# A change to a kernel

A Trainium2 kernel in raw Bass. Each change is traced through the code before it is run; then its result is given, and at the end why.

## The inputs

From the reference program:

~~~python
kernel_name = 'mk_vit_tower_d4_tok_img1024_r4_1d1927'
~~~

The reference program's inputs, by name, type and shape:

~~~text
x: float32 [16, 3, 96, 96]
L0_tok_cls_token: float32 [1, 1, 256]
L0_tok_cls_pos_embedding: float32 [1, 1, 256]
L0_tok_ln1_g: float32 [768]
L0_tok_ln1_b: float32 [768]
L0_tok_W: float32 [768, 256]
L0_tok_bias: float32 [256]
L0_tok_ln2_g: float32 [256]
L0_tok_ln2_b: float32 [256]
L0_attn_Wq: float32 [256, 256]
L0_attn_bq: float32 [256]
L0_attn_Wk: float32 [256, 256]
L0_attn_bk: float32 [256]
L0_attn_Wv: float32 [256, 256]
L0_attn_bv: float32 [256]
L0_attn_Wo: float32 [256, 256]
L0_attn_bo: float32 [256]
L0_attn_Weq: float32 [256, 256]
L0_attn_beq: float32 [256]
L0_attn_Wek: float32 [256, 256]
L0_attn_bek: float32 [256]
L0_attn_amp_w: float32 [16, 256]
L0_attn_amp_b: float32 [16]
L0_attn_ph_w: float32 [16, 256]
L0_attn_ph_b: float32 [16]
L0_attn_mix_w: float32 [16, 16, 16]
L0_attn_mix_b: float32 [16, 16]
L0_attn_ln_g: float32 [256]
L0_attn_ln_b: float32 [256]
L0_ffn_router_weight: float32 [16, 256]
L0_ffn_router_bias: float32 [16]
L0_ffn_gate_up_proj: float32 [16, 256, 512]
L0_ffn_gate_up_bias: float32 [16, 512]
L0_ffn_down_proj: float32 [16, 256, 256]
L0_ffn_down_bias: float32 [16, 256]
L1_attn_wq: float32 [2, 256, 128]
L1_attn_wk: float32 [2, 256, 128]
L1_attn_wv: float32 [2, 256, 128]
L1_attn_wo: float32 [2, 128, 256]
L1_ffn_Wr: float32 [256, 8]
L1_ffn_W1: float32 [8, 256, 352]
L1_ffn_W2: float32 [8, 256, 352]
L1_ffn_W3: float32 [8, 352, 256]
L2_attn_Wq: float32 [256, 256]
L2_attn_bq: float32 [256]
L2_attn_Wk: float32 [256, 256]
L2_attn_bk: float32 [256]
L2_attn_Wv: float32 [256, 256]
L2_attn_bv: float32 [256]
L2_attn_Wo: float32 [256, 256]
L2_attn_bo: float32 [256]
L2_ffn_w_ln1: float32 [256]
L2_ffn_w_ln2: float32 [256]
L2_ffn_W_kvd: float32 [256, 64]
L2_ffn_W_qd: float32 [256, 64]
L2_ffn_W_ku: float32 [64, 128]
L2_ffn_W_qu: float32 [64, 128]
L2_ffn_W_vu: float32 [64, 256]
L2_ffn_W_ropeq: float32 [64, 128]
L2_ffn_W_ropek: float32 [256, 128]
L2_ffn_W_o: float32 [256, 256]
L2_ffn_Wg_s: float32 [256, 256]
L2_ffn_Wu_s: float32 [256, 256]
L2_ffn_Wd_s: float32 [256, 256]
L2_ffn_Wg_r: float32 [7, 256, 256]
L2_ffn_Wu_r: float32 [7, 256, 256]
L2_ffn_Wd_r: float32 [7, 256, 256]
L2_ffn_W_router: float32 [256, 7]
L2_ffn_routing_bias: float32 [7]
L3_attn_in_proj_weight: float32 [768, 256]
L3_attn_in_proj_bias: float32 [768]
L3_attn_out_proj_weight: float32 [256, 256]
L3_attn_out_proj_bias: float32 [256]
L3_ffn_router_w: float32 [8, 256]
L3_ffn_w1: float32 [8, 256, 1024]
L3_ffn_w2: float32 [8, 1024, 256]
~~~

## The kernel

This version passes the check below. Parts that the changes do not touch are left out, as marked.

~~~python
from contextlib import ExitStack
import numpy as np
import concourse.bass as bass
from concourse import mybir
F32 = mybir.dt.float32
F32R = mybir.dt.float32r
U32 = mybir.dt.uint32
ALU = mybir.AluOpType
ACT = mybir.ActivationFunctionType
AX = mybir.AxisListType
P = 128
IMAGES, SEQ, D = 16, 37, 256
# ... lines 13 to 16 left out
PADDED = TILES * P
LAST = TOKENS - (TILES - 1) * P
HALF = TOKENS // 2
Q_COLS = PADDED + 64
KT = D // P
PK = PATCH_DIM // P
HEADS, HD = 16, 16
HPT = P // HD
# ... lines 25 to 52 left out
WEIGHT_FROM, WEIGHT_COLS = offsets([p for parts in WEIGHTS.values() for p in parts])
WEIGHT_AT, FIRST_COLS = offsets(WEIGHTS["tok"] + WEIGHTS["l0"])
# ... lines 55 to 76 left out
def constants():
# ... lines 78 to 93 left out
    sparse = np.zeros((SEQ, SEQ), f)
    for r in range(SEQ):
        sparse[r, r] = 1
# ... lines 97 to 173 left out
def build(nc, a, out):
    with ExitStack() as ctx:
# ... lines 176 to 190 left out
        ps = ctx.enter_context(nc.psum_tensor("ps", [P, 8, 512], F32))
# ... lines 192 to 196 left out
        xn = sb("xn", [P, TILES, D])
# ... lines 198 to 200 left out
        def weight(name, k=KT):
            at, width = WEIGHT_AT[name]
            return w_sb[:, at:at + width].rearrange("p (k n) -> p k n", k=k)
# ... lines 204 to 206 left out
        def row(name, n=None):
            at, width = ROW_AT[name]
            return row_sb[:, at:at + (n or width)]
        def const(name):
            at, width = CONST_AT[name]
            return const_sb[:, at:at + width]
# ... lines 213 to 218 left out
        def stay_awake(pe, count, bank=1):
            for _ in range(count):
                pe.matmul(ps[:, bank, 0:P], ident, ident, start=True, stop=True)
# ... lines 222 to 259 left out
        def latents_of(w):
            def follow(pe, t):
                if t == 0:
                    pe.wait_ge(loaded["mla"], 16)
                for k in range(KT):
                    pe.matmul(ps[:, 4 + t // 4, (t % 4) * P:(t % 4 + 1) * P], w[:, k, :], x_fm[:, k, t * P:(t + 1) * P],
                              start=(k == 0), stop=(k == KT - 1))
            return follow
        def norm_parts(src, dst, rms=False, scale=None, follow=None):
# ... lines 269 to 299 left out
            def tensor(pe):
# ... lines 301 to 310 left out
                stay_awake(pe, 5)
# ... lines 312 to 321 left out
            def scalar(act):
                for t in range(TILES):
                    act.wait_ge(norm["turned"], TILES * n + t + 1)
                    c = slice(t * P, (t + 1) * P)
                    if scale is None:
# ... lines 327 to 329 left out
                    for k in range(KT):
                        mv = act.activation(x_fm[:, k, c], ps[:, t % 4, k * P:(k + 1) * P], ACT.Copy, scale=col(scale, k))
                    mv.then_inc(norm["copied"], 1)
            return vector, gpsimd, tensor, scalar
        def load(sp, layer):
            parts = WEIGHTS[layer]
            to, at = WEIGHT_AT[parts[0][0]][0], WEIGHT_FROM[parts[0][0]][0]
            width = sum(WEIGHT_FROM[parts[-1][0]]) - at
            sp.dma_start(w_sb[:, to:to + width], a["weights"][:, at:at + width]).then_inc(loaded[layer], 16)
# ... lines 339 to 342 left out
        def fetch(sp, name, width, e, u):
            sp.dma_start(expert_w[0][:, u, 0:width], a[name][bass.ds(e, 1), :, :].rearrange("e p n -> p (e n)"))\
                .then_inc(s_w[u], 16)
        def tokens():
            with ExitStack() as st:
# ... lines 348 to 359 left out
                vector, gpsimd, tensor, scalar = norm_parts(h, xn, follow=values_of("l0", value_terms("l0_v")))
                ON_ACT = 4
                tok_w = weight("tok_w", PK)
# ... lines 363 to 373 left out
                with nc.Block() as block:
                    @block.sync
                    def _(sp):
                        sp.dma_start(w_sb[:, w_at:w_at + half_w], a["weights"][:, w_from:w_from + half_w])\
                            .then_inc(loaded["tok"], 16)
                        for t in range(TILES):
                            patches(sp, t, t % 2 == 0)
                        sp.wait_ge(s_pat[3], 16)
                        sp.wait_ge(s_fm[3], 16)
                        load(sp, "l0")
                        sp.dma_start(row_sb[:, FIRST_ROW:], a["rows"][:, FIRST_ROW:]
                                     .broadcast_to([P, ROW_COLS - FIRST_ROW])).then_inc(loaded["rows"], 16)
                        sp.wait_ge(loaded["l0"], 16)
                        load(sp, "l1")
                    @block.scalar
                    def _(act):
# ... lines 390 to 407 left out
                        for k in range(ON_ACT):
                            act.activation(tok_ws[:, k, :], tok_w[:, k, :], ACT.Copy, scale=col("ln1_g", k))\
# ... lines 410 to 418 left out
                    def _(pool):
# ... lines 420 to 435 left out
                        pool.tensor_tensor(row("cls"), row("cls"), row("cls_pos"), ALU.add).then_inc(s_cls, 1)
# ... lines 437 to 440 left out
                        for g, (t0, t1) in enumerate(GROUPS):
# ... lines 442 to 445 left out
                            group_power(pool, stat_bufs["affine"], GROUPS[g], False, s_rstd2)
                            pool.wait_ge(s_rstd2, 2 * g + 1)
                            r = stat_bufs["affine"][3][:, t0:t1]
# ... lines 449 to 451 left out
                    def _(pe):
# ... lines 453 to 469 left out
                        stay_awake(pe, 6, 2)
# ... lines 471 to 491 left out
                        stay_awake(pe, 14)
                        tensor(pe)
                    @block.vector
                    def _(dve):
                        link, signal, wait, count = ordered(dve, s_chain)
                        _, mv, ve, _ = stat_bufs["norm"]
                        stats2, mv2, ve2, r2 = stat_bufs["affine"]
                        def fix(t):
                            if t == 0:
                                dve.wait_ge(s_cls, 1)
                            link(dve.tensor_scalar(fixed[:, t, :], row("ln2_b"), const("is_patch")[:, t:t + 1], None,
                                                   ALU.mult))
                            dve.scalar_tensor_tensor(out=fixed[:, t, :], in0=row("cls"), scalar=const("is_cls")[:, t:t + 1],
                                                     in1=fixed[:, t, :], op0=ALU.mult, op1=ALU.add).then_inc(s_fix, 1)
                        def first(g):
# ... lines 507 to 516 left out
                            for t in range(t0, t1):
                                signal(dve.scalar_tensor_tensor(out=h[:, t, :], in0=z[t], scalar=mv2[:, t, 0:1],
                                                                in1=row("ln2_g"), op0=ALU.subtract, op1=ALU.mult))
# ... lines 520 to 543 left out
        def affine_first(dve, link, signal, wait, x, s_mm, s_var, gain, value, g):
            bufs = stat_bufs["affine"]
# ... lines 546 to 579 left out
        def attend(tag, placed, later, ctx_fm, q_fm, k_fm, eq_fm=None, ek_fm=None, mask=None, mask_op=None, scale=1.0, then=None):
            second = eq_fm is not None
            NMM = 2 if second else 1
            SETS = 1 if second else 2
# ... lines 584 to 589 left out
            v_bd, _, s_placed, _, place = placed
            with ExitStack() as st:
                k_bd = sb(f"{tag}_k_bd", [P, IMAGES, NMM, KT, QUAD, SEQ], where=st)
                if second:
# ... lines 594 to 599 left out
                e_sc = sb(f"{tag}_e_sc", [P, HEADS, SEQ], where=st) if second else None
# ... lines 601 to 603 left out
                p_left = sb(f"{tag}_p_left", [P, BLOCKS, IMAGES * STRIDE], where=st)
                recip = sb(f"{tag}_recip", [P, 2, HEADS], where=st)
                ctx_tm = sb(f"{tag}_ctx_tm", [P, 2, HEADS, HD], where=st)
                s_kbd, s_kbd_v, s_scores, s_read, s_soft, s_shift, s_probs, s_pt, s_pfm, s_av, s_ctx, s_ct, s_ctfm, s_norm, \
                    s_pad, s_end, s_clear_p, s_none, s_left, s_kbd_a = (sem(f"{tag}_{n}", st) for n in (
                        "kbd", "kbd_v", "scores", "read", "soft", "shift", "probs", "pt", "pfm", "av", "ctx", "ct", "ctfm",
# ... lines 610 to 617 stand in the diff
                by_pool = [builds(n)[ON_DVE[n]:] for n in range(BUNCH)]
                def bunch(n):
                    return n if n < REST else n - 1
                def made(parts, n):
                    return sum(len(p) for p in parts[0:n + 1])
                def bank(n, m):
                    return 2 * m if second else 2 * (n % 2)
                def keys(eng, b, m):
                    src = (k_fm, ek_fm)[m][:, :, b * SEQ:(b + 1) * SEQ]
                    return eng.tensor_tensor(k_bd[:, b, m, :, :, :],
                                             spread(src, "p k (o j) -> p k o j", [P, KT, QUAD, SEQ], o=1), hm, ALU.mult)
                def act_keys(act, n, m):
                    src = (k_fm, ek_fm)[m][:, :, 4 * n * SEQ:4 * (n + 1) * SEQ].rearrange("p k (b j) -> p b k j", j=SEQ)
                    for o in range(QUAD):
                        act.activation(k_bd[:, 4 * n:4 * n + 4, m, :, o, :], src, ACT.Copy,
                                       scale=const("headmask4")[:, o:o + 1]).then_inc(s_kbd_a, 1)
# ... lines 634 to 640 left out
                with nc.Block() as block:
                    @block.sync
                    def _(sp):
                        place(sp, later)
                        if then is not None:
                            then(sp)
                    @block.gpsimd
                    def _(pool):
                        for n in range(BUNCH):
                            for b, m in by_pool[n]:
                                keys(pool, b, m).then_inc(s_kbd, 1)
                            if n == 0:
                                pool.memset(probs[:, :, HEADS * SEQ:], 0.0).then_inc(s_pad, 1)
                        pool.memset(p_left[:, :, :], 0.0).then_inc(s_clear_p, 1)
                        pool.memset(ctx_fm[:, :, TOKENS:], 0.0).then_inc(s_end, 1)
# ... lines 656 to 668 stand in the diff
                                act.wait_ge(s_pt, e + 1)
                                if e >= 2 and e != REST:
                                    act.wait_ge(s_av, e - 1)
                                if e == REST:
                                    act.wait_ge(s_clear_p, 1)
                                for b0, b1 in ((0, 4), (4, BLOCKS)):
# ... lines 675 to 683 left out
                            if 0 <= n - 3:
# ... lines 685 to 687 left out
                                if e != REST:
                                    dst = ctx_fm[:, :, 4 * bunch(e) * SEQ:4 * (bunch(e) + 1) * SEQ]
# ... lines 690 to 692 left out
                                else:
                                    dst = ctx_fm[:, :, 0:TOKENS].rearrange("p k (b j) -> p k b j", j=SEQ)[:, :, :, WIDE:SEQ]
                                    act.activation(dst, src.rearrange("p (k b r) -> p k b r", k=KT, b=IMAGES)[:, :, :, 0:LEFT],
                                                   ACT.Copy).then_inc(s_ctfm, 1)
                            if n < STEPS:
# ... lines 698 to 700 left out
                                act.activation(probs[:, n % 2, 0:HEADS * SEQ],
                                               shifted[:, n % 2, :, :].rearrange("p h j -> p (h j)"),
                                               ACT.Exp, scale=scale).then_inc(s_probs, 1)
                    @block.tensor
                    def _(pe):
# ... lines 706 to 717 left out
                        def contexts(e):
                            pe.wait_ge(s_ctx, e + 1)
                            if e >= 1:
                                pe.wait_ge(s_ctfm, e)
                            for k in range(KT):
                                mm = pe.transpose(ps[:, 7, k * P:(k + 1) * P],
# ... lines 724 to 732 stand in the diff
                                    if (bunch(n), NMM - 1) in by_act:
                                        pe.wait_ge(s_kbd_a, QUAD * (by_act.index((bunch(n), NMM - 1)) + 1))
                                else:
                                    pe.wait_ge(s_kbd, made(by_pool, BUNCH - 1))
                                    pe.wait_ge(s_kbd_a, QUAD * len(by_act))
                                    pe.wait_ge(s_left, NMM)
# ... lines 739 to 754 left out
                                mm.then_inc(s_scores, 1)
                            if n == STEPS:
                                pe.wait_ge(s_read, STEPS)
                                pe.wait_ge(s_pfm, 2 * REST + 2)
                                rest_values(range(0, BLOCKS // 2))
                            if 0 <= n - 1 < STEPS:
# ... lines 761 to 769 stand in the diff
                                mm.then_inc(s_pt, 1)
                            if n == STEPS:
                                rest_values(range(BLOCKS // 2, BLOCKS)).then_inc(s_av, 1)
                            if 0 <= n - 3 < REST:
                                contexts(n - 3)
                            if 0 <= n - 2 < STEPS and n - 2 != REST:
                                e = n - 2
# ... lines 777 to 791 left out
                        stay_awake(pe, 3)
                        contexts(STEPS - 1)
                        stay_awake(pe, 4)
                    @block.vector
                    def _(dve):
# ... lines 797 to 806 left out
                        for n in range(STEPS + 2):
                            if n < STEPS:
                                u = n % 2
                                own_mask = mask[:, SEQ:] if n == REST else mask[:, 0:SEQ]
# ... lines 811 to 813 left out
                                if n >= 2:
                                    dve.wait_ge(s_probs, n - 1)
                                if second:
# ... lines 817 to 819 left out
                                else:
                                    dve.tensor_tensor(raw, scores(n, 0), mask4, mask_op).then_inc(s_read, 1)
# ... lines 822 to 839 left out
        def project(tag, layer, jobs, v_terms, v_bias=None, v_tm=None, pads=(), between=None, prepare=None, then=None, layers=(), made=True):
# ... lines 841 to 849 left out
            with ExitStack() as st:
# ... lines 851 to 859 left out
                with nc.Block() as block:
                    @block.tensor
                    def _(pe):
# ... lines 863 to 884 left out
                        if rot:
                            pe.wait_ge(s_vout, TILES)
                            stay_awake(pe, 4 if swap is False else 14, 7)
                    @block.vector
                    def _(dve):
# ... lines 890 to 912 left out
                        for i, ((_, _, dst, bias, _, _), half) in enumerate(units):
# ... lines 914 to 930 left out
                            elif slot % 2:
                                dve.wait_ge(s_unit, i + 1)
                                dst, src = dst[:, c0:c0 + HALF], ps[:, slot, 0:HALF]
                                if bias is None:
                                    dve.tensor_copy(dst, src).then_inc(s_free[slot], 1)
                                else:
                                    dve.tensor_scalar(dst, src, bias, None, ALU.add).then_inc(s_free[slot], 1)
                            other_stage("dve", dve, i)
                    @block.scalar
                    def _(act):
                        if not rot:
                            for i, ((_, _, dst, bias, _, _), half) in enumerate(units):
                                slot, c0 = i % slots, half * HALF
                                if slot % 2 == 0:
                                    act.wait_ge(s_unit, i + 1)
                                    act.activation(dst[:, c0:c0 + HALF], ps[:, slot, 0:HALF], ACT.Identity,
                                                   bias=0.0 if bias is None else bias).then_inc(s_free[slot], 1)
                                other_stage("act", act, i)
                        if swap:
                            for i in range(len(units)):
                                slot = i % slots
                                act.wait_ge(s_t, i + 1)
                                if i >= 2:
                                    act.wait_ge(s_free[(i - 2) % slots], (i - 2) // slots + 1)
                                for low, high in ((0, 64), (64, 0)):
                                    act.activation(swapped[low:low + 64, i % 2, :], ps[high:high + 64, slot, 0:HALF],
                                                   ACT.Copy).then_inc(s_swap, 1)
                    @block.gpsimd
                    def _(pool):
                        for p in pads:
                            pool.memset(p, 0.0).then_inc(s_pads, 1)
                        if prepare is not None:
                            prepare(pool)
                        if rot:
                            for i, ((_, _, dst, _, _, _), half) in enumerate(units[:-1]):
                                c0 = half * HALF
                                pool.wait_ge(s_t, i + 1)
                                pool.wait_ge(s_free[i % slots], i // slots + 1)
                                pool.tensor_tensor(dst[:, c0:c0 + HALF], t1[:, i % RING, :], t2[:, i % RING, :],
                                                   ALU.add).then_inc(s_sum, 1)
                        for i in range(len(units)):
                            other_stage("pool", pool, i)
                    @block.sync
                    def _(sp):
                        if own_v:
                            for t in range(TILES):
                                sp.wait_ge(s_vout, t + 1)
                                sp.dma_start(v_dram[t * P:(t + 1) * P, :], v_tm[:, t, :]).then_inc(s_vd, 16)
                            sp.wait_ge(s_vd, 16 * TILES)
                        other_stage("sp", sp, 0)
                        if then is not None:
                            then(sp)
                        for name in layers:
                            load(sp, name)
        def plain(w_name, dst, bias=None):
            w = weight(w_name)
            return [([(w[:, k, m * P:(m + 1) * P], x_fm[:, k, :]) for k in range(KT)], None, dst[:, m, :],
# ... lines 988 to 1000 stand in the diff
                            for k in range(KT):
                                mm = pe.matmul(ps[:, 4 + t // 2, (t % 2) * D:(t % 2 + 1) * D],
                                               ctx_fm[:, k, t * P:(t + 1) * P],
                                               weight(w_name)[:, k, :], start=(k == 0), stop=(k == KT - 1))
                            if t % 2 or t == TILES - 1:
                                mm.then_inc(s_mm, 1)
                        if two:
                            stay_awake(pe, 26)
                        tensor(pe)
                    @block.scalar
                    def _(act):
                        scalar(act)
                    @block.gpsimd
                    def _(pool):
                        if bias is not None:
                            for t in range(TILES):
                                pool.tensor_tensor(target[:, t, :], target[:, t, :], bias, ALU.add)\
                                    .then_inc(s_bias, 1)
                        if affine is not None:
                            for t in range(TILES):
                                pool.tensor_tensor(h[:, t, :], h[:, t, :], affine[1], ALU.add).then_inc(s_off, 1)
                        if two:
                            for g, tiles in enumerate(GROUPS):
                                pool.wait_ge(s_var, g + 1)
                                group_power(pool, stat_bufs["affine"], tiles, False, s_rstd)
                        gpsimd(pool)
                    @block.vector
                    def _(dve):
                        link, signal, wait, count = ordered(dve, s_add)
                        def value(t):
                            if bias is not None:
                                dve.wait_ge(s_bias, t + 1)
                            return dve.tensor_tensor(target[:, t, :], ps[:, 4 + t // 2, (t % 2) * D:(t % 2 + 1) * D],
                                                     target[:, t, :], ALU.add)
                        def ready(dve, g):
# ... lines 1036 to 1039 left out
                            else:
# ... lines 1041 to 1044 left out
                                _, mv, _, r = stat_bufs["affine"]
                                if affine is not None:
                                    dve.wait_ge(s_off, TILES)
                                for t in range(*GROUPS[g]):
                                    if affine is not None:
                                        signal(dve.scalar_tensor_tensor(
                                            out=h[:, t, :], in0=target[:, t, :], scalar=r[:, t:t + 1],
                                            in1=h[:, t, :], op0=ALU.mult, op1=ALU.add))
                                    else:
                                        signal(dve.tensor_scalar(to[:, t, :], target[:, t, :], mv[:, t, 0:1],
                                                                 r[:, t:t + 1], ALU.subtract, ALU.mult))
                            wait()
                        def first(g):
                            affine_first(dve, link, signal, wait, target, s_mm, s_var,
                                         None if affine is None else affine[0], value, g)
# ... lines 1060 to 1062 left out
        def mix_values(st, v_fm, v_tm):
# ... lines 1064 to 1075 left out
            def tensor(pe, i):
                if i == 3:
                    for t in range(TILES):
                        for k in range(KT):
                            mm = pe.matmul(ps[:, 4, t * 32:(t + 1) * 32], x_fm[:, k, t * P:(t + 1) * P],
                                           weight("l0_ampph")[:, k, :], start=(k == 0), stop=(k == KT - 1))
                    mm.then_inc(s_ap, 1)
                t = i - FIRST
                if 0 <= t < TILES:
                    if t >= 3:
                        pe.wait_ge(s_sup, t - 2)
                    for k in range(KT):
                        mm = pe.matmul(ps[:, 5 + t % 3, k * D:(k + 1) * D], v_fm[:, k, t * P:(t + 1) * P],
                                       weight("l0_mix")[:, k, :], start=True, stop=True)
                    mm.then_inc(s_mm, 1)
            def scalar(act, i):
                if i == 4:
# ... lines 1093 to 1096 left out
                    act.activation(sn[:, :, :], ph[:, :, :], ACT.Sin, scale=PI).then_inc(s_act, 1)
                    act.activation(hs[:, :, :], ph[:, :, :], ACT.Sin, scale=PI / 2).then_inc(s_act, 1)
            def vector(dve, i):
                if i == 3:
# ... lines 1101 to 1103 left out
                    link(dve.tensor_tensor(
                        ap_[:, :, :], ps[:, 4, 0:TILES * 32].rearrange("p (t n) -> p t n", t=TILES),
                        spread(row("l0_ampphb"), "p (a n) -> p a n", [P, TILES, 32], a=1), ALU.add))
# ... lines 1107 to 1117 left out
                if 0 <= t < TILES:
# ... lines 1119 to 1123 left out
                    link(dve.tensor_tensor(bank, bank, row("l0_mixb"), ALU.add))
# ... lines 1125 to 1145 left out
        def attend_wide(replica, ctx_fm, q_fm, k_fm, scale):
            pairs = IMAGES // 2
            units = pairs * KT
            with ExitStack() as st:
# ... lines 1150 to 1155 left out
                s_scores, s_chain, s_probs, s_pt, s_pfm, s_av, s_ctx, s_ct, s_ctfm, s_total = (
                    sem(f"l1_{n}", st) for n in ("scores", "chain", "probs", "pt", "pfm", "av", "ctx",
                                                 "ct", "ctfm", "total"))
                with nc.Block() as block:
                    @block.tensor
                    def _(pe):
                        for q in range(2):
                            for p in range(4 * q, 4 * q + 4):
                                for hd in range(KT):
                                    for s in range(2):
                                        c = (2 * p + s) * SEQ
                                        mm = pe.matmul(
                                            ps[64 * s:64 * s + 64, q, ((p % 4) * 2 + hd) * SEQ:((p % 4) * 2 + hd + 1) * SEQ],
                                            q_fm[:, hd, c:c + 64], k_fm[:, hd, c:c + SEQ], start=True, stop=True)
                            mm.then_inc(s_scores, 1)
                        for b in range(4):
                            if b in (0, 2):
                                stay_awake(pe, 3, 7)
                            pe.wait_ge(s_probs, b // 2 + 1)
# ... lines 1175 to 1199 left out
                        stay_awake(pe, 5, 6)
                    @block.vector
                    def _(dve):
                        link, signal, wait, count = ordered(dve, s_chain)
                        for q in range(2):
                            dve.wait_ge(s_scores, q + 1)
                            sc = ps[:, q, 0:8 * SEQ].rearrange("p (n j) -> p n j", j=SEQ)
                            link(dve.tensor_tensor(sc, sc, spread(const("causal")[:, 2 * SEQ:], "p (a j) -> p a j",
                                                                        [P, 8, SEQ], a=1), ALU.add))
                            link(dve.tensor_reduce(top[:, q, :], sc, AX.X, ALU.max))
                            signal(dve.tensor_tensor(shifted[:, q, :, :], sc,
                                                           spread(top[:, q, :], "p (n o) -> p n o", [P, 8, SEQ], o=1),
                                                           ALU.subtract))
                        for q in range(2):
                            dve.wait_ge(s_probs, q + 1)
                            signal(dve.tensor_reduce(total[:, 8 * q:8 * q + 8], shifted[:, q, :, :], AX.X, ALU.add))
                        wait()
                        link(dve.reciprocal(total[:, :], total[:, :]))
                        for b in range(4):
                            dve.wait_ge(s_av, b + 1)
                            dve.tensor_tensor(
                                ctx_tm[0:PAIR, 2 * b:2 * b + 2, :].rearrange("p a (h d) -> p (a h) d", h=KT),
                                ps[0:PAIR, (6 + b) % 8, :].rearrange("p (n d) -> p n d", n=4),
                                spread(total[0:PAIR, 4 * b:4 * b + 4], "p (n o) -> p n o", [PAIR, 4, P], o=1),
                                ALU.mult).then_inc(s_ctx, 1)
                    @block.scalar
                    def _(act):
                        for q in range(2):
                            act.wait_ge(s_chain, 3 * (q + 1))
                            act.activation(shifted[:, q, :, :], shifted[:, q, :, :], ACT.Exp, scale=scale)\
                                .then_inc(s_probs, 1)
                        for b in range(4):
                            act.wait_ge(s_pt, b + 1)
                            act.activation(p_fm[0:SEQ, 4 * b:4 * b + 4, :],
                                           ps[0:SEQ, 2 + b, :].rearrange("p (n r) -> p n r", n=4)[:, :, 0:PAIR],
                                           ACT.Copy).then_inc(s_pfm, 1)
                        for b in range(4):
                            act.wait_ge(s_ct, b + 1)
                            for p in range(2):
                                src = ps[:, 2 + b, p * 2 * P:(p + 1) * 2 * P].rearrange("p (k s j) -> p k s j", k=KT, s=2)
                                c = (2 * b + p) * 2 * SEQ
                                act.activation(ctx_fm[:, :, c:c + 2 * SEQ].rearrange("p k (s j) -> p k s j", s=2),
                                               src[:, :, :, 0:SEQ], ACT.Copy).then_inc(s_ctfm, 1)
        def placed_across(where):
# ... lines 1244 to 1247 left out
            ON_DVE, PIECE = 24, 2
            s_placed = [sem(f"l3a_placed{i}", where) for i in range(len(parts))]
            def clear(pool):
                pool.memset(v_bd[:, 0:8, :, :, 0:HD], 0.0).then_inc(s_clear, 1)
                pool.memset(v_bd[:, 8:ON_DVE, :, :, 0:HD], 0.0).then_inc(s_clear, 1)
# ... lines 1253 to 1255 left out
            def clear_piece(dve, i):
                b0 = ON_DVE + i * PIECE
                dve.memset(v_bd[:, b0:b0 + PIECE, :, :, 0:HD], 0.0).then_inc(s_clear_v, 1)
            def place(sp, which):
                src = v_dram[0:TOKENS, :].rearrange("(s b) (k h d) -> s b k h d", b=SEQ, k=KT, h=HPT)
                for part in which:
                    b0, b1 = parts[part]
                    sp.wait_ge(s_clear, min(part + 1, 2))
                    if part == 2:
                        sp.wait_ge(s_clear_v, (4 * groups - ON_DVE) // PIECE)
# ... lines 1266 to 1270 left out
        def attend_across(placed, ctx_fm, q_fm, k_fm, scale):
# ... lines 1272 to 1274 left out
            v_bd, s_clear, s_placed, _, place, _, s_clear_v = placed
            with ExitStack() as st:
# ... lines 1277 to 1284 left out
                s_stage, s_kbd, s_kbd_v, s_scores, s_shift, s_probs, s_pt, s_pfm, s_av, s_ctx, \
# ... lines 1286 to 1292 left out
                def block_diagonal(eng, n, u, c):
                    src = k_fm[:, :, bass.ds(n * 4 + c, TOKENS)]
                    src = src.rearrange("p k (s b) -> p k b s", b=SEQ)[:, :, 0:1, :]
                    return eng.tensor_tensor(k_bd[:, u, c, :, :, :], src.broadcast_to([P, KT, HPT, S]), hm, ALU.mult)
                with nc.Block() as block:
                    @block.sync
                    def _(sp):
                        place(sp, (1, 2))
                        fetch_l3(sp)
                    @block.gpsimd
                    def _(pool):
                        def step(n, u, r, has):
                            if not has(n):
                                return
                            if has(n - 2):
                                pool.wait_ge(s_scores, n - 1)
                            for c in range(AT_FIRST if isinstance(n, int) and n == 0 else ON_POOL):
                                block_diagonal(pool, n, u, c).then_inc(s_kbd, 1)
                        pipeline(pool, groups, 0, step)
                    @block.scalar
                    def _(act):
                        act.preload_act_table(ACT.Exp)
                        act.sem_inc(s_ctfm, 1)
                        def stage(n, u):
                            act.activation(q_st[:, u, :, :, 0:S], positions(q_fm, n), ACT.Copy).then_inc(s_stage, 1)
                        def step(n, u, r, has):
# ... lines 1319 to 1335 left out
                            if has(n):
                                act.wait_ge(s_shift, n + 1)
                                act.activation(probs[:, u, :], shifted[:, u, :, :].rearrange("p h j -> p (h j)"),
                                               ACT.Exp, scale=scale).then_inc(s_probs, 1)
                        pipeline(act, groups, 2, step)
                    @block.tensor
                    def _(pe):
                        def step(n, u, r, has):
                            v = 1 - u
                            if has(n - 1):
                                pe.wait_ge(s_probs, n)
# ... lines 1347 to 1429 left out
                    def _(act):
                        act.activation(lat[:, 0:512], ps[:, 4, 0:512], ACT.Copy).then_inc(s_cp, 1)
                    @block.vector
                    def _(dve):
                        dve.tensor_copy(lat[:, 512:TOKENS], ps[:, 5, 0:TOKENS - 512]).then_inc(s_cp, 1)
                    @block.gpsimd
                    def _(pool):
                        pool.memset(lat[:, TOKENS:], 0.0).then_inc(s_cp, 1)
# ... lines 1438 to 1450 left out
        def tiled_experts(tag, w_in, E, top, widths, router, bias=None, clipped=False, down_b=None,
# ... lines 1452 to 1466 left out
            with ExitStack() as st:
# ... lines 1468 to 1545 left out
                with nc.Block() as block:
# ... lines 1547 to 1731 left out
                    def _(act):
# ... lines 1733 to 1746 left out
                        def copy_x(n):
# ... lines 1748 to 1754 left out
                            for k in range(KT):
                                act.activation(xg_fm[:, n % 2, k, :], ps[:, 2 + n % 2, k * P:(k + 1) * P], ACT.Copy,
                                               scale=col(x_scale, k)).then_inc(s_xfm, 1)
                        if dense is None:
                            copy_x(0)
                        for n in range(S + NT + 1):
# ... lines 1761 to 1763 left out
                            if n < NT and clipped:
# ... lines 1765 to 1770 left out
                                for m in range(MT):
                                    c = bias_at + MT + m
                                    act.activation(up_sb[:, n % 2, m * P:(m + 1) * P], ps[:, 1, m * P:(m + 1) * P],
                                                   ACT.Identity, bias=ring[:, n % RING, c:c + 1]).then_inc(s_upb, 1)
# ... lines 1775 to 2018 left out
        def column_experts(tag, held, w_in, E, top, H, R, gu_by, dn_by, after, ahead=(), bias=None, dense=None, source=None,
# ... lines 2020 to 2036 left out
            with ExitStack() as st:
# ... lines 2038 to 2123 left out
                with nc.Block() as block:
                    @block.sync
                    def _(sp):
                        sp.dma_start(x_dram.rearrange("(t p) d -> p t d", p=P), source[:, :, :]).then_inc(s_xd, 16)
                        for name in ahead:
                            load(sp, name)
                        sp.wait_ge(s_expert, 1)
                        for n in range(NS if mine["sp"][0] else 0):
                            if n >= 2:
                                sp.wait_ge(s_up, S + n - 1)
                            for c in mine["sp"][0]:
                                e = held_by(sp, n, c)
                                sp.dma_start(own_gu[:, c - 1, n % 2, :],
                                             a[w_in][bass.ds(e + first, 1), :, 0:GU].rearrange("e p n -> p (e n)"))\
                                    .then_inc(s_gu[c][n % 2], 16)
                        bring_back(sp, range(0, TILES, 2))
# ... lines 2140 to 2175 left out
                    def _(pe):
# ... lines 2177 to 2213 left out
                        for n in range(N + 2):
                            r = n - S
                            if n < N:
# ... lines 2217 to 2221 left out
                                for which, (_, wide, s_made, s_free) in enumerate(parts):
                                    if n >= 2:
                                        pe.wait_ge(s_free, n - 1)
                                    to = made_at(n, which)
# ... lines 2226 to 2289 left out
                    def _(act):
# ... lines 2291 to 2303 left out
                        def copy_x(n):
# ... lines 2305 to 2311 left out
                            for k in range(KT if S else 0):
                                act.activation(xg_fm[:, n % 2, k, :], src[:, k * P:(k + 1) * P], ACT.Copy,
                                               scale=col(x_scale, k)).then_inc(s_xfm, 1)
# ... lines 2315 to 2504 left out
        def chunked_experts():
# ... lines 2506 to 2516 left out
            with ExitStack() as st:
# ... lines 2518 to 2544 left out
                s_mm, s_chain, s_tables, s_zero, s_chosen, s_cnt, s_in, s_marks, s_hits, s_sums, s_rows, s_to, s_xd, s_e, s_idx = (
                    sem(f"l3r_{n}", st) for n in ("mm", "chain", "tables", "zero", "chosen", "cnt", "in", "marks", "hits",
                                                  "sums", "rows", "to", "xd", "e", "idx"))
# ... lines 2548 to 2569 left out
                with nc.Block() as block:
                    @block.sync
                    def _(sp):
                        def fetch_expert(n):
                            w, s_here, _ = w_slot(n)
                            sp.dma_start(w[:, 0:width], a["l3_experts"][n, :, :]).then_inc(s_here, 16)
                        sp.dma_start(x_dram.rearrange("(t p) d -> p t d", p=P), xn[:, :, :]).then_inc(s_xd, 16)
                        for n in range(2, E):
                            if n >= RING:
                                sp.wait_ge(s_down, 2 * (n - RING + 1))
                            fetch_expert(n)
                        finish(sp, range(0, TILES, 2))
                        sp.wait_ge(s_out, 16 * TILES)
                    @block.tensor
                    def _(pe):
                        stay_awake(pe, 12)
# ... lines 2586 to 2595 left out
                        stay_awake(pe, 16)
# ... lines 2597 to 2605 left out
                        stay_awake(pe, 10)
# ... lines 2607 to 2655 left out
                        stay_awake(pe, 28)
# ... lines 2657 to 2664 left out
                    def _(act):
                        for i, table in enumerate(("before", "ones")):
                            act.activation(tables[:, i, :], const(table), ACT.Copy).then_inc(s_tables, 1)
                        act.wait_ge(s_idx, 1)
                        act.activation(share[:, 1, :], share[:, 1, :], ACT.Exp).then_inc(s_e, 1)
                        act.preload_act_table(ACT.Gelu)
                        for e in range(E):
                            for j in range(MT // 2):
                                act.wait_ge(s_up, e * 4 + j + 1)
                                if e >= 2 and j == 0:
                                    act.wait_ge(s_down, 2 * (e - 1))
                                act.activation(hid[:, e % 2, 2 * j:2 * j + 2, :].rearrange("p i c -> p (i c)"),
                                               ps[:, 1 + j, 0:2 * CHUNK], ACT.Gelu).then_inc(s_hid, 1)
                        finish(act, range(1, TILES, 2))
                    @block.vector
                    def _(dve):
# ... lines 2681 to 2684 left out
                        rank = ranks("l3", st, link, signal, dve, lg[:, :, :], E)
# ... lines 2686 to 2811 left out
        def fetch_l3(sp):
            for u in range(2):
                fetch(sp, "l3_experts", l3_width, u, u)
        tokens()
        with ExitStack() as st:
            q_fm, eq_fm, ek_fm = (sb(f"l0_{n}", [P, KT, Q_COLS], where=st) for n in ("q_fm", "eq_fm", "ek_fm"))
            k_fm = sb("l0_k_fm", [P, KT, PADDED], where=st)
            placed = placed_values("l0a", st)
            with ExitStack() as st2:
# ... lines 2821 to 2823 left out
                project("l0p", "l0", plain("l0_v", v_fm, "l0_bv") + plain("l0_q", q_fm, "l0_bq")
                        + plain("l0_k", k_fm, "l0_bk") + plain("l0_eq", eq_fm, "l0_beq")
                        + plain("l0_ek", ek_fm, "l0_bek"), value_terms("l0_v"), row("l0_bv"), v_tm,
                        pads=(q_fm[:, :, TOKENS:], eq_fm[:, :, TOKENS:], ek_fm[:, :, TOKENS:], v_fm[:, :, TOKENS:]), between=mixing,
                        prepare=placed[3])
            ctx_fm = sb("l0_ctx_fm", [P, KT, PADDED], where=st)
            attend("l0a", placed, range(HEADS), ctx_fm, q_fm, k_fm, eq_fm, ek_fm, mask=const("decay"), scale=0.25)
            project_out("l0o", ctx_fm, "l0_o", row("l0_bo"), xn, (h, xn, False, None, logits_of(weight("l0_router"))), affine=(row("l0_ln_g"), row("l0_ln_b")))
        at = WEIGHT_AT["l0_down_b"][0]
        tiled_experts("l0e", "l0_experts", L0_E, L0_TOP, (P, P), weight("l0_router"), row("l0_rb"), clipped=True,
                      down_b=w_sb[0:L0_E, at:at + D], after="l1")
        recycle()
        with ExitStack() as st1:
# ... lines 2837 to 2841 left out
            with ExitStack() as st:
                q_fm, k_fm, ctx_fm = (sb(f"l1_{n}", [P, KT, PADDED], where=st) for n in ("q_fm", "k_fm", "ctx_fm"))
                jobs = []
                for w, dst in (("l1_q", q_fm), ("l1_k", k_fm)):
                    for terms, _, d, _, _, _ in plain(w, dst):
                        jobs.append((terms, "swap", d, None, const("cos1"), const("sin1")))
                v_img, s_vimg = sb("l1_v_img", [P, IMAGES, D], where=st), sem("l1_vimg", st)
                project("l1p", "l1", jobs, value_terms("l1_v"), pads=(q_fm[:, :, TOKENS:], ctx_fm[:, :, TOKENS:]),
                        then=bring_l1)
                attend_wide((v_img, s_vimg), ctx_fm, q_fm, k_fm, 1.0 / P)
                project_out("l1o", ctx_fm, "l1_o", None, h, (h, xn, False, None, logits_of(weight("l1_router"))))
            column_experts("l1e", (l1_w, s_l1w, 16), "l1_experts", L1_E, 2, L1_HID, 32, ('dve', 'dve', 'sp'), ('dve', 'dve', 'act'), after="l2",
                           ahead=("l2", "mla"), diag_in=w_sb[:, FIRST_COLS:])
# ... lines 2855 to 2861 stand in the diff
            q_fm = sb("l2_q_fm", [P, KT, Q_COLS], where=st)
            k_fm, ctx_fm = (sb(f"l2_{n}", [P, KT, PADDED], where=st) for n in ("k_fm", "ctx_fm"))
# ... lines 2864 to 2873 stand in the diff
            k_fm, ctx_fm = (sb(f"mla_{n}", [P, KT, PADDED], where=st) for n in ("k_fm", "ctx_fm"))
            placed = placed_values("mlaa", st)
            latents("mlal", lat)
            one = {n: weight(f"mla_{n}", 1)[:, 0, :] for n in ("q", "qrot", "k_lat", "v")}
            jobs = []
            for m in range(KT):
                f = slice(m * P, (m + 1) * P)
                jobs.append(([(one["q"][:, f], lat)], [(one["qrot"][:, f], lat)], q_fm[:, m, :], None,
                             const("cos2"), const("sin2")))
                jobs.append(([(one["k_lat"][:, f], lat)] + [(weight("mla_k")[:, k, f], x_fm[:, k, :]) for k in range(KT)],
                             [(weight("mla_krot")[:, k, f], x_fm[:, k, :]) for k in range(KT)], k_fm[:, m, :], None,
                             const("cos2"), const("sin2")))
            project("mlap", "mla", jobs, [(one["v"], lat)], pads=(q_fm[:, :, TOKENS:],), prepare=placed[3], made=False,
                    then=lambda sp: placed[4](sp, range(HPT)))
            attend("mlaa", placed, range(HPT, HEADS), ctx_fm, q_fm, k_fm, mask=const("causal")[:, 0:2 * SEQ], mask_op=ALU.add, scale=0.25)
            project_out("mlao", ctx_fm, "mla_o", None, xn, (xn, x0n, True, "w_ln2", logits_of(weight("mla_router"))))
        column_experts("l2e", (l2_w[:, 1:, :], s_l2w, 16), "l2_experts", L2_E - 1, 2, D, 32, ("dve", "dve", "sp"),
                       ("dve", "dve", "act"), after="l3", bias=row("mla_rb", L2_E - 1),
                       dense=(l2_w[:, 0, :], s_l2w, 16, xn, "w_ln2"), source=x0n)
# ... lines 2893 to 2895 left out
        with ExitStack() as st:
            q_fm = sb("l3_q_fm", [P, KT, Q_COLS], where=st)
            k_fm, ctx_fm = (sb(f"l3_{n}", [P, KT, PADDED], where=st) for n in ("k_fm", "ctx_fm"))
            placed = placed_across(st)
            project("l3p", "l3", plain("l3_q", q_fm, "l3_bq") + plain("l3_k", k_fm, "l3_bk"), value_terms("l3_v"),
                    row("l3_bv"), pads=(q_fm[:, :, TOKENS:], k_fm[:, :, TOKENS:], ctx_fm[:, :, TOKENS:]),
                    prepare=placed[3], then=lambda sp: placed[4](sp, (0,)), between=placed[5])
            attend_across(placed, ctx_fm, q_fm, k_fm, 0.25)
            project_out("l3o", ctx_fm, "l3_o", row("l3_bo"), h, (h, xn, False, None, logits_of(weight("l3_router"))))
# ... lines 2905 to 2915 left out
def layout(i):
# ... lines 2917 to 2943 left out
    w["mla_lat"] = rows_of(np.concatenate([i["L2_ffn_W_qd"], i["L2_ffn_W_kvd"]], 1))
# ... lines 2945 to 2953 left out
    both = np.where(np.arange(D)[None] % HD < 8, qu, qr)
# ... lines 2955 to 2977 left out
    c["w_ln1"], c["w_ln2"] = cols(i["L2_ffn_w_ln1"]), cols(i["L2_ffn_w_ln2"])
# ... lines 2979 to 2981 left out
    r = {"cls": i["L0_tok_cls_token"], "cls_pos": i["L0_tok_cls_pos_embedding"], "tok_b": i["L0_tok_bias"],
# ... lines 2983 to 2985 left out
         "l2_bv": i["L2_attn_bv"], "l2_bo": i["L2_attn_bo"],
# ... lines 2987 to 3023 left out
~~~

## The check

Each version is built for the chip and then run in the instruction-level simulator with its race detector on. The run must end, and the outputs must be finite and agree with the reference within bounds. A version can fail by a data race, a semaphore race, a deadlock, NaN or inf, wrong values, a read of memory that it has not written, or a refusal by the build. The simulator fills memory that was never written with NaN and refuses most reads of bytes that still belong to an earlier tile.

## Change 1, to the kernel above

~~~diff
--- before.py
+++ after.py
@@ -610,8 +610,10 @@
                         "norm", "pad", "end", "clear_p", "none", "left", "kbd_a"))
                 hm = spread(const("headmask4"), "p (a h o) -> p a h o", [P, KT, QUAD, SEQ], a=1, o=1)
                 queries = (q_fm, eq_fm)[:NMM]
-                ON_DVE = (4, 1, 0, 0) if second else (2, 0, 0, 0)
-                by_act = ((2, 1), (3, 1)) if second else ((3, 0),)
+                ON_DVE = (4, 0, 0, 0) if second else (2, 0, 0, 0)
+                by_act = ((1, 1), (2, 1)) if second else ((1, 0),)
+                AHEAD = (10, 16, 8, 0, 0) if second else (10, 12, 8, 0, 0)
+                BETWEEN = (4, 4, 0, 4)
                 def builds(n):
                     return [(4 * n + c, m) for c in range(4) for m in range(NMM) if (n, m) not in by_act]
                 by_dve = [builds(n)[:ON_DVE[n]] for n in range(BUNCH)]
@@ -656,13 +658,13 @@
                     @block.scalar
                     def _(act):
                         act.preload_act_table(ACT.Exp)
+                        for n, m in by_act:
+                            act_keys(act, n, m)
                         for m, fm in enumerate(queries):
                             act.activation(q_left[:, m, :, :], fm[:, :, 0:PADDED], ACT.Copy, scale=0.0).then_inc(s_none, 1)
                         act.wait_ge(s_none, NMM)
                         for m, fm in enumerate(queries):
                             act.activation(own_slots(q_left[:, m, :, :]), last_rows(fm, SLOT), ACT.Copy).then_inc(s_left, 1)
-                        for n, m in by_act:
-                            act_keys(act, n, m)
                         for n in range(STEPS + 3):
                             if 0 <= n - 1 < STEPS:
                                 e = n - 1
@@ -724,9 +726,9 @@
                                                   ctx_tm[:, e % 2, k * HPT:(k + 1) * HPT, :]
                                                   .rearrange("p h d -> p (h d)"), ident)
                             mm.then_inc(s_ct, 1)
-                        stay_awake(pe, 8)
                         for n in range(STEPS + 2):
                             if n < STEPS:
+                                stay_awake(pe, AHEAD[n], 5)
                                 if n != REST:
                                     pe.wait_ge(s_kbd, made(by_pool, bunch(n)))
                                     pe.wait_ge(s_kbd_v, made(by_dve, bunch(n)))
@@ -761,9 +763,11 @@
                                 e = n - 1
                                 if e == 0:
                                     pe.wait_ge(s_pad, 1)
-                                pe.wait_ge(s_probs, e + 1)
                                 if e >= 1:
                                     pe.wait_ge(s_pfm, 2 * e)
+                                if e < len(BETWEEN):
+                                    stay_awake(pe, BETWEEN[e], 5)
+                                pe.wait_ge(s_probs, e + 1)
                                 for b in range(BLOCKS):
                                     mm = pe.transpose(ps[0:K3, 4 + b // 4, (b % 4) * P:(b % 4 + 1) * P],
                                                       probs[:, e % 2, b * K3:(b + 1) * K3], ident)
@@ -988,13 +992,17 @@
                      None if bias is None else col(bias, m), None, None) for m in range(KT)]
         def value_terms(w_name):
             return [(weight(w_name)[:, k, :], x_fm[:, k, :]) for k in range(KT)]
-        def project_out(tag, ctx_fm, w_name, bias, target, norm_args, affine=None, to=None):
+        def project_out(tag, ctx_fm, w_name, bias, target, norm_args, affine=None, to=None, fetch=None):
             two = affine is not None or to is not None
             vector, gpsimd, tensor, scalar = norm_parts(*norm_args)
             with ExitStack() as st:
                 s_mm, s_add, s_bias, s_var, s_rstd, s_off = (
                     sem(f"{tag}_{n}", st) for n in ("omm", "oadd", "obias", "ovar", "orstd", "ooff"))
                 with nc.Block() as block:
+                    @block.sync
+                    def _(sp):
+                        if fetch is not None:
+                            fetch(sp)
                     @block.tensor
                     def _(pe):
                         for t in range(TILES):
@@ -2855,7 +2863,8 @@
         recycle()
         st0 = ExitStack()
         l2_w, s_l2w = sb("l2_w", [P, L2_E, 3 * KT * D], where=st0), sem("l2_w", st0)
-        def bring_l2(sp):
+        def bring_later(sp):
+            load(sp, "l3")
             sp.dma_start(l2_w[:, :, :], a["l2_experts"].rearrange("e p n -> p e n")).then_inc(s_l2w, 16)
         x0n = sb("mla_x0n", [P, TILES, D], where=st0)
         with ExitStack() as st:
@@ -2864,10 +2873,10 @@
             placed = placed_values("l2a", st)
             project("l2p", "l2", plain("l2_q", q_fm, "l2_bq") + plain("l2_k", k_fm, "l2_bk"), value_terms("l2_v"),
                     row("l2_bv"), pads=(q_fm[:, :, TOKENS:],), prepare=placed[3],
-                    then=lambda sp: placed[4](sp, range(6)), layers=("l3",))
-            attend("l2a", placed, range(6, HEADS), ctx_fm, q_fm, k_fm, mask=const("sparse"), mask_op=ALU.mult, scale=0.25,
-                   then=bring_l2)
-            project_out("l2o", ctx_fm, "l2_o", row("l2_bo"), h, (xn, x0n, True, "w_ln1", latents_of(weight("mla_lat"))), to=xn)
+                    then=lambda sp: placed[4](sp, range(6)))
+            attend("l2a", placed, range(6, HEADS), ctx_fm, q_fm, k_fm, mask=const("sparse"), mask_op=ALU.mult, scale=0.25)
+            project_out("l2o", ctx_fm, "l2_o", row("l2_bo"), h, (xn, x0n, True, "w_ln1", latents_of(weight("mla_lat"))), to=xn,
+                        fetch=bring_later)
         with ExitStack() as st:
             lat = sb("mla_lat_fm", [P, PADDED], where=st)
             q_fm = sb("mla_q_fm", [P, KT, Q_COLS], where=st)
~~~

### Trace

1. Hunks in order.
   - `attend` constants: `ON_DVE` and `by_act` change the split of the `k_bd` builds (counts on `s_kbd`, `s_kbd_v`, `s_kbd_a`). `AHEAD` and `BETWEEN` are new tuples.
   - ACT: the `act_keys` loop moves ahead of the `q_left` copies.
   - PE: `stay_awake(pe, 8)` (bank 1) is removed, and `stay_awake(pe, AHEAD[n], 5)` opens every step below STEPS.
   - PE: the `s_probs` wait moves below the `s_pfm` wait, with `stay_awake(pe, BETWEEN[e], 5)` between them.
   - `project_out`: a new sync body and a `fetch` argument.
   - `bring_l2` becomes `bring_later`, which also loads "l3" into `w_sb`. The l2 calls move that load from `project` and the `l2_w` DMA from `attend` to `project_out`.

2. Build counts. `builds(n)` drops any (n, m) in `by_act`. With `second`, n=0 has 8 pairs, 4 to DVE and 4 to Pool. n=1 drops m=1, leaving 4 pairs, all for Pool since `ON_DVE[1]` is 0. n=2 likewise has 4, and n=3 has 8. Pool totals run 4, 8, 12, 20 and DVE stays at 4. PE waits `made(by_pool, bunch(n))` and `made(by_dve, bunch(n))`, computed from the same lists. The DVE emission lines are left out.

3. ACT counts. `act_keys` increments `s_kbd_a` QUAD times per entry. At n=1 with `second`, (1, 1) has index 0, so PE waits QUAD; at n=2 it waits 2*QUAD. The masked entries of bunch 3 now come from Pool and are covered by `s_kbd`. Without `second` the only entry is (1, 0), and PE waits QUAD at n=1. The rest step waits `QUAD * len(by_act)`. These thresholds match what they protect.

4. Does moving `act_keys` above `q_left` break an ACT dependency? It reads `k_fm` or `ek_fm` and `const("headmask4")`, and writes `k_bd`. The `q_left` instructions touch other buffers, and `act.wait_ge(s_none, NMM)` still stands between the zero copy and `own_slots`. Nothing in the key copies depends on either, so this closes.

5. Shapes of the probability transposes. The target is `ps[0:K3, 4 + b // 4, (b % 4) * P:(b % 4 + 1) * P]` for b in `range(BLOCKS)`. HEADS*SEQ is 592 and `probs` has a zeroed pad after it. K3 rows cannot exceed 128 partitions, so BLOCKS is at least 5. The ACT split `((0, 4), (4, BLOCKS))` agrees. Block 4 therefore lands in bank 5, columns 0:128.

6. Where does the new warm-up write? `stay_awake` issues `pe.matmul(ps[:, bank, 0:P], ident, ident, start=True, stop=True)`. With bank 5 it writes all 128 partitions, columns 0:128: exactly the bytes of block 4. Score banks are the pairs that start at `2 * m` or `2 * (n % 2)`, so the region shared is that of the transposes. The question is whether every earlier reader of bank 5 has finished.

7. First trips on PE, taking the step count from the five entries of `AHEAD`. The last context is `contexts(STEPS - 1)` while the loop form covers `n - 3 < REST`, which fits REST = 4.
   - n=0: 10 matmuls into bank 5, then scores(0). No transposes have run, so no reader in this block is pending.
   - n=1: 16 (or 12) matmuls into bank 5, then scores(1). Then e=0: `s_pad` wait, no `s_pfm` wait since e is 0, 4 matmuls, the `s_probs >= 1` wait, and the transposes into banks 4 and 5, with `mm.then_inc(s_pt, 1)`. After that, `n == STEPS` is false, `n - 3` is -2 and `n - 2` is -1, so nothing else is issued in this trip.
   - n=2: the first instructions are `stay_awake(pe, AHEAD[2], 5)`, 8 matmuls. No wait stands between them and the transposes of e=0.

8. ACT at the same time. At its n=1, e=0, it does `act.wait_ge(s_pt, e + 1)`, i.e. `s_pt >= 1`, then handles (0, 4) and (4, BLOCKS) by copying out of PSUM; PE counts these as two `s_pfm` increments per e. The copy lines themselves are left out, but PE's `s_pfm, 2 * e` guard on reusing banks 4 and 5, and the split at block 4, fix the second copy as the reader of bank 5. That copy can start only after `s_pt` reaches 1, the very moment PE is free to run the 8 matmuls.

9. Does a wait close it? The first PE wait on `s_pfm` for e=0 is `pe.wait_ge(s_pfm, 2 * e)` with e=1, i.e. `s_pfm >= 2`, later in n=2, after `stay_awake` and scores(2). The `s_kbd`, `s_kbd_v` and `s_kbd_a` waits also come after the warm-up and say nothing of the copies. In-order issue on PE orders the matmuls after the transposes, not after ACT's read. The Trainium skill's PSUM page says a TensorE write and a ScalarE read in one bank and quadrant at once is a collision, with no arbitration. Even apart from a collision, the identity product can replace block 4 before ACT reads it. The unordered pair stands.

10. Other trips. The `BETWEEN` matmuls for e=1 come after `s_pfm >= 2`, so both copies of e=0 are complete; e=3 follows `s_pfm >= 6`. Those are ordered. Moving the `s_probs` wait below is harmless, as it still precedes the transposes. `AHEAD[3]` and `AHEAD[4]` are 0 and issue nothing. The fault is confined to n=2, but it occurs in all three calls of `attend`, first in "l0a".

11. The moved DMAs. `load(sp, "l3")` previously ran in l2's `project`, while l2_o and the mla weights were already needed, so its `w_sb` target was disjoint from them; running later adds no new reader. `l2_w` belongs to `st0` and `column_experts` receives `s_l2w` with 16. In `project_out` the parameter `fetch` shadows the outer function only there, and is called as `fetch(sp)`. Calls without it have an empty sync body. Nothing fails here.

12. Weighing. Build counts, key order and the DMA move are consistent. The 8 identity matmuls into bank 5 at step 2 have no order against ACT's copy of block 4 from step e=0, on every schedule, beginning in the first attention. The forecast is that the race detector reports this PSUM pair before any wrong value reaches a comparison.

Verdict before the run: it fails with a data race (chance of passing: 4 in 100).

### Result

The version failed with a data race.

~~~text
PsumBankConflict: PSUM bank conflict (core 0): Activation READ(ps) and the earlier PE WRITE(ps) both use PSUM bank 5, partitions 0-31, and nothing orders them: the earlier instruction is PE instruction #259 and engine Activation is only synchronized with PE instructions through #251.
Prior Instruction I-877 :  PE Matmult out=[dt.float32@ps_set+2560:[[4096, 128], [1, 128]]] in=[dt.float32@const_sb_set:[[3018, 128], [1, 128]], dt.float32@const_sb_set:[[3018, 128], [1, 128]]] start_tensor_calc=True stop_tensor_calc=True tile_size=(128, 128) tile_position=(0, 0) 
Current Instruction I-723 : ACT Activation out=[dt.float32@l0a_p_fm_set+512:[[1536, 111], [1, 256]]] in=[dt.float32@ps_set+2560:[[4096, 111], [1, 256]], 0, 1, 0] func=ActivationFunctionType.Copy  update:S[l0a_pfm]++1
~~~

## Trying a fix

Steps 7 to 9 found it: PE #259, writing bank 5, is the eighth `AHEAD[2]` matmul; Activation I-723, the `l0a_p_fm` copy, is synchronized only through #251, before those eight. The early warm-up needs a bank without pending readers; bank 7's first printed use is `contexts(0)` at n=3.

~~~diff
--- before.py
+++ after.py
@@ -729,5 +729,5 @@
                         for n in range(STEPS + 2):
                             if n < STEPS:
-                                stay_awake(pe, AHEAD[n], 5)
+                                stay_awake(pe, AHEAD[n], 7)
                                 if n != REST:
                                     pe.wait_ge(s_kbd, made(by_pool, bunch(n)))
~~~

`AHEAD` is nonzero only for n = 0, 1, 2, and PE first uses bank 7 for contexts at n=3, so the warm-up there meets no reader and needs no new wait. The `BETWEEN` matmuls in bank 5 already follow `s_pfm`. Left-out value products may share bank 7, but their first issue follows `AHEAD[2]`. The remaining risk is a second fault in the moved loads or key builds, which look consistent. Chance of passing: 87 in 100.

The patched version passed the check.

The run confirms that no report is left in the check; it was not run on a chip. Moving the `AHEAD` matmuls to bank 7 cures the fault with no added wait, and gives up no part of the change. "The `BETWEEN` matmuls in bank 5 already follow `s_pfm`" fails at e=0: `if e >= 1` skips that wait, and no earlier copy exists. Which bank the left-out value products use stayed a guess.

## Why change 1 failed

A PE write into a PSUM bank and quadrant that another engine reads must be ordered after the completion of every earlier read there; queue order after PE's own transposes does not supply that. The rule follows from the engines' independence and the skill's PSUM page. Before the change `stay_awake(pe, 8)` ran ahead of the loop, in bank 1, and from e=1 on the transposes into bank 5 waited for `s_pfm`. A chip would be exposed too (not run): that page gives a collision error for such a write and read in one bank and quadrant at once, and an early matmul would overwrite block 4.

The trace in hindsight. The forecast before the first run was right, and steps 7 to 9 decided it.

Two side statements of the trace are false. Step 6 calls the warm-up's region exactly the bytes of block 4, but block 4 has K3 = 111 partitions, as the message's copy shows, and the warm-up writes all 128. The other is step 7's REST = 4. At `n == STEPS` PE waits `s_pfm, 2 * REST + 2` before it issues the transposes of e = STEPS - 1, so with STEPS = 5 a REST of 4 would deadlock and REST is at most 3. The fault at n=2 does not rest on it. Step 5's "at least 5" is now exact: the copy's 256 columns give BLOCKS = 6.

Step 7 inferred STEPS = 5 from the length of `AHEAD`, and step 8 took the copy from left-out lines; the message confirms the copy. Step 11's disjoint `w_sb` target was a guess about left-out offsets. The patched version keeps the moved DMAs and the new build counts, so the check accepts them. The failing version stopped in "l0a", so the same fault in "l2a" and "mlaa" was never reported on its own; the one patched line serves all three calls.

To carry over. When warm-up matmuls are added or moved in a pipelined PE loop, find every read of their PSUM bank that may still be pending from an earlier trip. Either PE must wait for it before the warm-up, not only before the next real write, or the warm-up must go to a bank with no pending reader, as it does here.
